# A change to a kernel

A Trainium2 kernel in Tile. Each change is traced through the code before it is run; then its result is given, and at the end why.

## The inputs

From the reference program:

~~~python
kernel_name = 'mk_adj_resnorm_d2_adj_512_022de6'
def setup_inputs(seed: int = 0):
    np.random.seed(seed)
    _w = jnp.asarray
    def _rec_inputs():
        import jax
        import jax.numpy as jnp
        _gk = jax.random.key(seed)
        x = -0.0002928 + 1 * jax.random.normal(jax.random.fold_in(_gk, 1), (32, 512, 512), jnp.float32)
        _w = (1.0 + jnp.arange(512, dtype=jnp.float32)) ** -0.5
        _w = _w / _w.mean()
        _pij = jnp.clip(0.03125 * _w[:, None] * _w[None, :], 0.0, 1.0)
        _a = jax.random.uniform(jax.random.fold_in(_gk, 2), (512, 512)) < _pij
        _a = jnp.logical_or(_a, jnp.eye(512, dtype=bool))
        _af = _a.astype(jnp.float32)
        adj = _af
        return x, adj
    x, adj = _rec_inputs()
    def _L0_gnn_setup():
        import jax, jax.numpy as jnp
        import numpy as np
        B, N, D = (4, 2048, 512)
        H, HD = (8, 64)
        key = jax.random.key(seed)
        ks = jax.random.split(key, 6)
        x = jax.random.normal(ks[0], (B, N, D), dtype=jnp.float32)
        adj = (jax.random.uniform(ks[1], (N, N)) < 0.1).astype(jnp.float32)
        adj = jnp.maximum(adj, jnp.eye(N, dtype=jnp.float32))
        s = 0.02
        Wq = jax.random.normal(ks[2], (D, H * HD), dtype=jnp.float32) * s
        Wk = jax.random.normal(ks[3], (D, H * HD), dtype=jnp.float32) * s
        Wv = jax.random.normal(ks[4], (D, H * HD), dtype=jnp.float32) * s
        bq = jnp.zeros((H * HD,), dtype=jnp.float32)
        bk = jnp.zeros((H * HD,), dtype=jnp.float32)
        bv = jnp.zeros((H * HD,), dtype=jnp.float32)
        return {'x': x, 'adj': adj, 'Wq': Wq, 'bq': bq, 'Wk': Wk, 'bk': bk, 'Wv': Wv, 'bv': bv}
    _L0_gnn_all = _L0_gnn_setup()
    _L0_gnn_in = {k: v for k, v in _L0_gnn_all.items() if k in ('Wq', 'bq', 'Wk', 'bk', 'Wv', 'bv', )}
    del _L0_gnn_all
    def _L1_gnn_setup():
        import jax, jax.numpy as jnp
        import numpy as np
        B, N, F_IN, F_OUT = (16, 2048, 512, 512)
        key = jax.random.key(seed)
        k1, k2, k3 = jax.random.split(key, 3)
        x = jax.random.normal(k1, (B, N, F_IN), dtype=jnp.float32)
        adj = jax.random.uniform(k2, (N, N), dtype=jnp.float32)
        bound = np.sqrt(6.0 / F_OUT)
        weight = jax.random.uniform(k3, (F_IN, F_OUT), dtype=jnp.float32, minval=-bound, maxval=bound)
        bias = jnp.zeros((F_OUT,), dtype=jnp.float32)
        return {'x': x, 'adj': adj, 'weight': weight, 'bias': bias}
    _L1_gnn_all = _L1_gnn_setup()
    _L1_gnn_in = {k: v for k, v in _L1_gnn_all.items() if k in ('weight', 'bias', )}
    del _L1_gnn_all
    return {
        "x": x,
        "adj": adj,
        "L0_gnn_Wq": _L0_gnn_in["Wq"],
        "L0_gnn_bq": _L0_gnn_in["bq"],
        "L0_gnn_Wk": _L0_gnn_in["Wk"],
        "L0_gnn_bk": _L0_gnn_in["bk"],
        "L0_gnn_Wv": _L0_gnn_in["Wv"],
        "L0_gnn_bv": _L0_gnn_in["bv"],
        "L1_gnn_weight": _L1_gnn_in["weight"],
        "L1_gnn_bias": _L1_gnn_in["bias"],
    }
~~~

## The kernel

This version passes the check below.

~~~python
from contextlib import ExitStack
import concourse.bass as bass
import concourse.tile as tile
from concourse import mybir
from concourse.bass import ts
from concourse.masks import make_identity
from concourse._compat import with_exitstack
F32 = mybir.dt.float32
I32 = mybir.dt.int32
U8 = mybir.dt.uint8
F32R = mybir.dt.float32r
AF = mybir.ActivationFunctionType
ALU = mybir.AluOpType
AX = mybir.AxisListType
P = 128
H = 8
HD = 64
EPS = 1e-5
MASKED = -1e9
FAR = 255.0
TINY = 1.1754943508222875e-38
CUT = 60.0
INV_LOW, INV_HIGH = 1e-25, 1e25
DEG_LOW, DEG_HIGH = 1e-12, 1e12
class InOrder:
    def __init__(self, tc, engine):
        self.tc, self.engine = tc, engine
    def __getattr__(self, name):
        op = getattr(self.engine, name)
        def pinned(*args, **kwargs):
            return self.tc.keep_in_program_order(op(*args, **kwargs))
        return pinned
@with_exitstack
def unshifted(
    ctx: ExitStack,
    tc: tile.TileContext,
    x: bass.AP,
    adj: bass.AP,
    Wq: bass.AP,
    bq: bass.AP,
    Wk: bass.AP,
    bk: bass.AP,
    Wv: bass.AP,
    bv: bass.AP,
    W1: bass.AP,
    b1: bass.AP,
    out: bass.AP,
):
    nc = tc.nc
    B, N, D = x.shape
    NT = N // P
    DT = D // P
    G = H // 2
    SCALE = 1.0 / HD**0.5
    tensor, vector, scalar, gpsimd = (InOrder(tc, e) for e in (nc.tensor, nc.vector, nc.scalar, nc.gpsimd))
    consts = ctx.enter_context(tc.tile_pool(name="consts", bufs=1))
    acts = ctx.enter_context(tc.tile_pool(name="acts", bufs=2))
    work = ctx.enter_context(tc.tile_pool(name="work", bufs=2))
    small = ctx.enter_context(tc.tile_pool(name="small", bufs=3))
    ps_mm = ctx.enter_context(tc.tile_pool(name="ps_mm", bufs=3, space=bass.MemoryType.PSUM))
    ps_sc = ctx.enter_context(tc.tile_pool(name="ps_sc", bufs=2, space=bass.MemoryType.PSUM))
    ps_av = ctx.enter_context(tc.tile_pool(name="ps_av", bufs=1, space=bass.MemoryType.PSUM))
    HALF = N // 2
    X = {}
    XT = consts.tile([P, 7, 2, HALF], F32, name="xT")
    def load_x(b, j):
        if b == 0 and j == 1:
            X[b, j] = work.tile([P, 8, DT, 32], F32, name="x1", tag="e", bufs=6)
        else:
            X[b, j] = acts.tile([P, 8, DT, 32], F32, name="x", bufs=1)
        for q in range(4):
            nc.sync.dma_start(
                X[b, j][32 * q : 32 * (q + 1)],
                x[b, ts(j, HALF), ts(q, P)].rearrange("(k s) (t r) -> s k t r", s=32, r=32),
            )
    def turn(b, j):
        vector.transpose(
            XT[:, 2 * j : 2 * j + 2].rearrange("p i u (k s) -> p (i u) k s", s=32),
            X.pop((b, j)).rearrange("p k t r -> p t k r"),
        )
        if j == 0 and b:
            load_x(b, 1)
    def combine(b, at):
        to, a, c = ((4, 2, 0), (5, 3, 4), (6, 3, 2), (2, 5, 1))[at]
        engine = gpsimd if b else vector
        engine.tensor_tensor(XT[:, to], XT[:, a], XT[:, c], ALU.subtract)
    R = {}
    def load_residual(b):
        if b < B - 2:
            t = acts.tile([P, NT, D], F32, name="xr", tag="zT", bufs=1)
            R[b] = [t[:, i, :] for i in range(NT)]
        elif b == B - 2:
            R[b] = [XT[:, i].rearrange("p u o -> p (u o)") for i in range(NT)]
        else:
            t = [acts.tile([P, 2, D], F32, name="xr2", tag="kq", bufs=5) for _ in range(2)]
            R[b] = [t[i // 2][:, i % 2, :] for i in range(NT)]
        for i in range(NT):
            nc.sync.dma_start(R[b][i], x[b, ts(i, P), :])
    def load_parts(w, name, engine):
        t = consts.tile([P, 7, 2, HALF], F32, name=name)
        for i in range(2):
            for q in range(4):
                engine.dma_start(
                    t[32 * q : 32 * (q + 1), 2 * i : 2 * i + 2].rearrange("r j u o -> r (j u) o"),
                    w[ts(q, P), ts(i, HALF)].rearrange("(t r) o -> r t o", r=32),
                )
        return t
    def weigh_part(t, engine, at):
        to, a, c, op = (
            (4, 2, 3, ALU.add), (5, 4, 0, ALU.subtract), (6, 0, 2, ALU.subtract), (2, 1, 5, ALU.subtract)
        )[at]
        engine.tensor_tensor(t[:, to], t[:, a], t[:, c], op)
    def weigh(t, engine):
        for at in range(4):
            weigh_part(t, engine, at)
    def load_row(v, name, engine):
        t = consts.tile([P, v.shape[0]], F32, name=name)
        engine.dma_start(t, bass.AP(tensor=v.tensor, offset=v.offset, ap=[[0, P], [1, v.shape[0]]]))
        return t
    def load_column(v, name):
        t = consts.tile([P, DT], F32, name=name)
        nc.sync.dma_start(t, v.rearrange("(t p) -> p t", p=P))
        return t
    load_x(0, 0)
    load_x(0, 1)
    wv = load_parts(Wv, "wv", nc.scalar)
    bv_r = load_row(bv, "bv_r", nc.scalar)
    bk_c = load_column(bk, "bk_c")
    bq_c = load_column(bq, "bq_c")
    wk = load_parts(Wk, "wk", nc.sync)
    wq = load_parts(Wq, "wq", nc.sync)
    adj_sb = acts.tile([P, NT, N], F32, name="yT")
    nc.sync.dma_start(adj_sb, adj.rearrange("(t p) o -> p t o", p=P))
    w1 = consts.tile([P, 7, 2, HALF], F32, name="w1")
    for i in range(2):
        nc.sync.dma_start(
            w1[:, 2 * i : 2 * i + 2].rearrange("p j u o -> p (j u) o"),
            W1[:, ts(i, HALF)].rearrange("(t p) o -> p t o", p=P),
        )
    b1_r = load_row(b1, "b1_r", nc.sync)
    ident = consts.tile([P, P], F32, name="ident")
    make_identity(nc, ident)
    minus_half = consts.tile([P, NT], F32, name="minus_half")
    gpsimd.memset(minus_half, -0.5)
    half = consts.tile([P, NT], F32, name="half")
    gpsimd.memset(half, 0.5)
    sel = consts.tile([P, 2, 32], F32, name="sel")
    gpsimd.memset(sel, 0.0)
    for c in range(2):
        gpsimd.memset(sel[:, c, c : c + 1], 1.0)
    FINE = consts.tile([P, B], F32, name="fine")
    maskT = consts.tile([P, NT, N], U8, name="maskT")
    adjT = consts.tile([P, NT, N], F32R, name="adjT")
    dis = consts.tile([P, NT], F32, name="dis")
    lost = consts.tile([P, NT], F32, name="lost")
    def adjacency(m):
        p = ps_mm.tile([P, N], F32, name="mm")
        for n in range(NT):
            tensor.transpose(p[:, ts(n, P)], adj_sb[:, n, ts(m, P)], ident)
        vector.tensor_scalar(maskT[:, m, :], p, 0.0, FAR, op0=ALU.is_equal, op1=ALU.mult)
        vector.tensor_copy(adjT[:, m, :], p)
        off = work.tile([P, N], F32, name="off", tag="e", bufs=6)
        vector.tensor_tensor(off, p, adjT[:, m, :], ALU.not_equal)
        vector.tensor_reduce(lost[:, m : m + 1], off, AX.X, ALU.add)
    deg = consts.tile([P, NT], F32, name="deg")
    rdeg = consts.tile([P, NT], F32, name="rdeg")
    eps2 = consts.tile([P, NT], F32, name="eps2")
    plain = consts.tile([P, NT], F32, name="plain")
    def degrees():
        vector.tensor_reduce(deg, adj_sb, AX.X, ALU.add)
        safe = consts.tile([P, NT], F32, name="safe")
        vector.tensor_scalar(safe, deg, DEG_LOW, None, op0=ALU.max)
        gpsimd.tensor_tensor(dis, safe, minus_half, ALU.pow)
        gpsimd.tensor_tensor(rdeg, safe, half, ALU.pow)
        vector.tensor_scalar(eps2, safe, EPS, None, op0=ALU.mult)
        vector.tensor_scalar(plain, deg, DEG_LOW, None, op0=ALU.is_gt)
        vector.scalar_tensor_tensor(plain, deg, DEG_HIGH, plain, op0=ALU.is_lt, op1=ALU.mult)
    KQ, V = {}, {}
    bias = consts.tile([P, 2, DT], F32, name="bias")
    step = consts.tile([P, 2, 2], F32, name="step")
    def biases():
        vector.tensor_copy(bias[:, 0], bk_c)
        vector.tensor_scalar(bias[:, 1], bq_c, SCALE, None, op0=ALU.mult)
        vector.tensor_sub(step, bias[:, :, 2:], bias[:, :, :2])
    def value_biases():
        vector.tensor_sub(bv_r[:, HALF:], bv_r[:, HALF:], bv_r[:, :HALF])
    def seven(multiply, first, middle, out):
        t = {}
        def piece(k, i, j):
            p = ps_mm.tile([P, 2, HALF], F32, name="mm")
            multiply(p, i, j)
            if k == 0:
                t["e1"] = work.tile([P, 2, HALF], F32, name="e1", bufs=1)
                first(t["e1"], p)
            elif k == 1:
                vector.tensor_add(out(0, 0), t["e1"], p)
            elif k == 2:
                t["u1"] = t["e1"]
                vector.tensor_add(t["u1"], t["e1"], p)
            elif k == 3:
                t["u2"] = work.tile([P, 2, HALF], F32, name="u2", bufs=1)
                middle(t["u2"], t["u1"], p)
            elif k == 4:
                vector.tensor_add(out(1, 1), t["u2"], p)
                vector.tensor_add(t["u1"], t["u1"], p)
            elif k == 5:
                vector.tensor_sub(out(1, 0), t["u2"], p)
            elif k == 6:
                vector.tensor_add(out(0, 1), t["u1"], p)
        order = [(0, 0), (1, 1), (5, 5), (6, 6), (4, 4), (3, 2), (2, 3)]
        return [(2.1, piece, (k, *args)) for k, args in enumerate(order)]
    def values_of(b):
        def multiply(p, i, j):
            for r in range(2):
                for u in range(2):
                    tensor.matmul(
                        p[:, r, :], XT[:, j, u, ts(r, P)], wv[:, i, u, :],
                        start=u == 0, stop=u == 1,
                    )
        def first(e1, p):
            V[b] = acts.tile([P, NT, D], F32, name="v")
            vector.tensor_add(e1, p, bv_r[:, None, :HALF].to_broadcast([P, 2, HALF]))
        def middle(u2, u1, p):
            vector.tensor_add(u2, u1, p)
            vector.tensor_add(u2, u2, bv_r[:, None, HALF:].to_broadcast([P, 2, HALF]))
        def out(i, j):
            return V[b][:, 2 * j : 2 * j + 2, ts(i, HALF)]
        return seven(multiply, first, middle, out)
    def keys_and_queries(b, r):
        def multiply(p, i, j):
            for c, w in enumerate((wk, wq)):
                for u in range(2):
                    tensor.matmul(
                        p[:, c, :], w[:, i, u, ts(r, P)], XT[:, j, u, :],
                        start=u == 0, stop=u == 1,
                    )
        def first(e1, p):
            for g in (r, r + 2):
                KQ[b, g] = acts.tile([P, 2, N], F32, name="kq", bufs=5)
            for c in range(2):
                scalar.activation(e1[:, c], p[:, c], AF.Identity, bias=bias[:, c, r : r + 1], scale=1.0)
        def middle(u2, u1, p):
            for c in range(2):
                vector.scalar_tensor_tensor(
                    u2[:, c], u1[:, c], step[:, c, r : r + 1], p[:, c], op0=ALU.add, op1=ALU.add
                )
        def out(i, j):
            return KQ[b, r + 2 * i][:, :, ts(j, HALF)]
        return seven(multiply, first, middle, out)
    def turns(b):
        return [(0, turn, (b, 0))], [(0, turn, (b, 1))] + [(0, combine, (b, k)) for k in range(4)]
    E, ACC, AV, SM, YT, HI, LO = {}, {}, {}, {}, {}, {}, {}
    def scores(s):
        b, g, jj = s
        E[s] = [work.tile([P, 2, N], F32, name="e", bufs=6) for _ in range(2)]
        for l in range(2):
            j = 2 * jj + l
            e = E[s][l]
            p = ps_sc.tile([P, 2, N], F32, name="sc")
            for k in range(2):
                r = slice(k * HD, (k + 1) * HD)
                tensor.matmul(p[:, k, :], KQ[b, g][r, 0, ts(j, P)], KQ[b, g][r, 1, :], start=True, stop=True)
            vector.scalar_tensor_tensor(
                e, p, CUT, maskT[:, j, None, :].to_broadcast([P, 2, N]), op0=ALU.min, op1=ALU.subtract
            )
            scalar.activation(e, e, AF.Exp)
    def accumulate(s):
        b, g, jj = s
        n = 2 * ORDER.index(g) + jj
        a = None
        if b == B - 1:
            if n in (2, 6, 7):
                a = XT[:, 0:2] if n == 7 else XT[:, 4:6]
                a = a.rearrange("p k u o -> p k (u o)")
            elif n == 3:
                a = acts.tile([P, 2, N], F32, name="acc3", tag="kq", bufs=5)
        if a is None and (jj == 0 or b == B - 1):
            a = work.tile([P, 2, N], F32, name="acc", bufs=2)
        if a is not None:
            ACC.setdefault((b, g), []).append(a)
            gpsimd.tensor_add(a, E[s][0], E[s][1])
        else:
            for l in range(2):
                gpsimd.tensor_add(ACC[b, g][0], ACC[b, g][0], E[s][l])
    def values(s):
        b, g, jj = s
        e = E.pop(s)
        if jj == 0:
            AV[b, g] = ps_av.tile([P, N], F32, name="av")
        av = AV[b, g]
        for l in range(2):
            j = 2 * jj + l
            for k in range(2):
                tensor.matmul(
                    av[k * HD : (k + 1) * HD, :], V[b][:, j, ts(2 * g + k, HD)], e[l][:, k, :],
                    start=j == 0, stop=j == NT - 1,
                )
        if jj == 0:
            return
        yb = work.tile([P, 4, NT, 32], F32, name="yb", bufs=1)
        vector.transpose(
            yb.rearrange("p l i s -> p i l s"), av.rearrange("p (i r l) -> p i l r", i=NT, l=4)
        )
        if g == ORDER[0]:
            YT[b] = acts.tile([P, NT, D], F32, name="yT")
        for q in range(4):
            nc.sync.dma_start(
                YT[b][:, :, (4 * g + q) * 32 : (4 * g + q + 1) * 32],
                yb[32 * q : 32 * (q + 1)],
            )
    def sums(b, c):
        p = ps_mm.tile([P, N], F32, name="mm")
        for q in range(4):
            parts = ACC[b, ORDER[2 * c + q // 2]]
            for k, a in enumerate(parts):
                tensor.matmul(
                    p[32 * q : 32 * (q + 1), :], sel[:, c, :], a[:, q % 2, :],
                    start=k == 0, stop=k == len(parts) - 1,
                )
        if c == 0:
            SM[b] = work.tile([P, N], F32, name="sT", bufs=1)
            if b < B - 1:
                scalar.copy(SM[b], p)
            else:
                vector.tensor_scalar(SM[b], p, 1e-36, None, op0=ALU.max)
        else:
            vector.scalar_tensor_tensor(SM[b], p, 1e-36, SM[b], op0=ALU.max, op1=ALU.add)
    def statistics(y, mv):
        st = small.tile([P, 6], F32, name="st")
        vector.bn_stats(st, y)
        vector.bn_aggr(mv, st)
    def roots(mv, eps):
        k = mv.shape[1]
        ve = small.tile([P, k], F32, name="ve")
        if eps is None:
            vector.tensor_scalar(ve, mv[:, :, 1], EPS, None, op0=ALU.add)
        else:
            vector.tensor_tensor(ve, mv[:, :, 1], eps, ALU.add)
        low = small.tile([P, k], F32, name="nmu")
        vector.tensor_scalar(low, mv[:, :, 0], -1.0, None, op0=ALU.mult)
        rstd = small.tile([P, k], F32, name="rstd")
        gpsimd.tensor_tensor(rstd, ve, minus_half[:, :k], ALU.pow)
        add = small.tile([P, k], F32, name="add")
        gpsimd.tensor_tensor(add, low, rstd, ALU.mult)
        return rstd, add
    def finish(b):
        t = {}
        def inverse(cs):
            sT = SM[b]
            p = ps_mm.tile([P, NT, 2, 2, 32], F32, name="mm")
            for i in range(NT):
                tensor.transpose(p[:, i].rearrange("p a k r -> p (a k r)"), sT[:, ts(i, P)], ident)
            if cs[0] == 0:
                t["inv"] = small.tile([P, NT, H], F32, name="inv")
            inv = t["inv"].rearrange("p i (a c k) -> p i a c k", a=2, c=2)
            for c in cs:
                vector.reciprocal(inv[:, :, :, c], p[:, :, :, :, c])
        def judge():
            inv = t["inv"].rearrange("p i h -> p (i h)")
            low = small.tile([P, NT * H], F32, name="low")
            vector.tensor_scalar(low, inv, INV_LOW, None, op0=ALU.is_gt)
            vector.scalar_tensor_tensor(low, inv, INV_HIGH, low, op0=ALU.is_lt, op1=ALU.mult)
            vector.tensor_reduce(FINE[:, b : b + 1], low, AX.X, ALU.add)
        def add(i):
            y = YT[b][:, i, :]
            vector.tensor_mul(
                y.rearrange("p (h d) -> p h d", h=H), y.rearrange("p (h d) -> p h d", h=H),
                t["inv"][:, i, :, None].to_broadcast([P, H, HD]),
            )
            gpsimd.tensor_add(y, y, R[b][i])
        def add_half(i, c):
            y = YT[b][:, i, :].rearrange("p (a c k d) -> p a c k d", a=2, c=2, k=2)
            r = R[b][i].rearrange("p (a c q) -> p a c q", a=2, c=2)
            inv = t["inv"][:, i, :].rearrange("p (a c k) -> p a c k", a=2, c=2)
            for a in range(2):
                vector.tensor_mul(
                    y[:, a, c], y[:, a, c], inv[:, a, c, :, None].to_broadcast([P, 2, HD])
                )
            to = y[:, :, c].rearrange("p a k d -> p a (k d)")
            gpsimd.tensor_add(to, to, r[:, :, c])
        def measure(i):
            if i == 0:
                t["mv"] = small.tile([P, NT, 2], F32, name="mv")
            statistics(YT[b][:, i, :], t["mv"][:, i, :])
        def root():
            t["rstd"], t["add"] = roots(t["mv"], None)
        def norm(i):
            if i == 0:
                if b < B - 1:
                    HI[b], LO[b] = (acts.tile([P, NT, D], F32R, name=k, bufs=1) for k in ("hi", "lo"))
                    LO[b] = [LO[b][:, k, :] for k in range(NT)]
                else:
                    HI[b] = acts.tile([P, NT, D], F32R, name="hi2", tag="v")
                    lo = [acts.tile([P, 2, D], F32R, name="lo2", tag="kq", bufs=5) for _ in range(2)]
                    LO[b] = [lo[k // 2][:, k % 2, :] for k in range(NT)]
            x1 = YT[b][:, i, :]
            scalar.activation(
                x1, x1, AF.Identity, bias=t["add"][:, i : i + 1], scale=t["rstd"][:, i : i + 1]
            )
            scalar.activation(HI[b][:, i, :], x1, AF.Copy, scale=dis[:, i : i + 1])
        def split(i):
            x1 = YT[b][:, i, :]
            vector.scalar_tensor_tensor(
                LO[b][i], x1, dis[:, i : i + 1], HI[b][:, i, :], op0=ALU.mult, op1=ALU.subtract
            )
            gpsimd.tensor_add(x1, x1, b1_r)
        def grow(i):
            x1 = YT[b][:, i, :]
            scalar.activation(x1, x1, AF.Copy, scale=rdeg[:, i : i + 1])
        def block(f):
            return [(0, f, (i,)) for i in range(NT)]
        return dict(
            early=[(0.6, inverse, ((0,),))] + [(0, add_half, (i, 0)) for i in range(NT)],
            late=[(0.6, inverse, ((1,),))] + [(0, add_half, (i, 1)) for i in range(NT)],
            inverse=[(0.6, inverse, ((0, 1),))], add=block(add), measure=block(measure), root=[(0, root, ())],
            judge=[(0, judge, ())], norm=block(norm), split=block(split), grow=block(grow),
        )
    def weave(side, main):
        out, done = [], 0
        for k, piece in enumerate(main):
            due = len(side) * (k + 1) // len(main)
            out += side[done:due] + [piece]
            done = due
        return out + side[done:]
    def convolve(b):
        t = {}
        last = b == B - 1
        def first(d):
            p = ps_mm.tile([P, N], F32, name="mm")
            for m in range(NT):
                tensor.matmul(p, HI[b][:, m, ts(d, P)], adjT[:, m, :], start=m == 0, stop=False)
                tensor.matmul(p, LO[b][m][:, ts(d, P)], adjT[:, m, :], start=False, stop=m == NT - 1)
            take(d, p, scalar.copy)
        def block(m):
            if m == 0:
                t["p"] = [ps_sc.tile([P, 2, N], F32, name="sc") for _ in range(2)]
            for d in range(DT):
                p = t["p"][d // 2][:, d % 2]
                tensor.matmul(p, HI[b][:, m, ts(d, P)], adjT[:, m, :], start=m == 0, stop=False)
                tensor.matmul(p, LO[b][m][:, ts(d, P)], adjT[:, m, :], start=False, stop=m == NT - 1)
        def unload(d):
            take(d, t["p"][d // 2][:, d % 2], vector.tensor_copy if d % 2 else scalar.copy)
        def take(d, p, copy):
            if d == 0:
                t["z"] = acts.tile([P, 4, 2, HALF], F32, name="zT", bufs=1)
            i, u = divmod(d, 2)
            z = t["z"].rearrange("p (j i) u n -> p j i u n", i=2)
            copy(z[:, :, i, u], p.rearrange("p (j n) -> p j n", j=2))
        def slot(k):
            return t["z"][:, k] if k < 4 else t["parts"][:, k - 4]
        def combine(at):
            if at == 0:
                t["parts"] = acts.tile([P, 3, 2, HALF], F32, name="parts", tag="hi", bufs=1)
            to, a, c = ((4, 2, 0), (5, 3, 4), (6, 3, 2), (2, 5, 1))[at]
            engine = vector if last and at < 2 else gpsimd
            engine.tensor_tensor(slot(to), slot(a), slot(c), ALU.subtract)
        def of(tile, i, j):
            return tile[:, 2 * j : 2 * j + 2, ts(i, HALF)]
        def second(k, i, j):
            p = ps_mm.tile([P, 2, HALF], F32, name="mm")
            for r in range(2):
                for u in range(2):
                    tensor.matmul(
                        p[:, r, :], slot(j)[:, u, ts(r, P)], w1[:, i, u, :], start=u == 0, stop=u == 1
                    )
            if k == 0:
                tags = dict(tag="lo", bufs=1) if b < B - 3 or b == B - 2 else dict(tag="v")
                t["y"] = acts.tile([P, NT, D], F32, name="y", **tags)
                t["e1"] = work.tile([P, 2, HALF], F32, name="e1", bufs=1)
                scalar.copy(t["e1"], p)
            y = t["y"]
            if k == 0:
                vector.tensor_add(of(y, 0, 0), of(YT[b], 0, 0), p)
            elif k == 1:
                vector.tensor_add(of(y, 0, 0), of(y, 0, 0), p)
            elif k == 2:
                vector.tensor_add(t["e1"], t["e1"], p)
                gpsimd.tensor_add(of(y, 0, 1), of(YT[b], 0, 1), t["e1"])
            elif k == 3:
                t["u2"] = work.tile([P, 2, HALF], F32, name="u2", bufs=1)
                vector.tensor_add(t["u2"], t["e1"], p)
                gpsimd.tensor_add(of(y, 1, 0), of(YT[b], 1, 0), t["u2"])
                gpsimd.tensor_add(of(y, 1, 1), of(YT[b], 1, 1), t["u2"])
            elif k == 4:
                vector.tensor_add(of(y, 0, 1), of(y, 0, 1), p)
            elif k == 5:
                vector.tensor_sub(of(y, 1, 0), of(y, 1, 0), p)
            elif k == 6:
                vector.tensor_add(of(y, 0, 1), of(y, 0, 1), p)
                vector.tensor_add(of(y, 1, 1), of(y, 1, 1), p)
        def measure(n):
            if n == 0:
                t["mv"] = small.tile([P, NT, 2], F32, name="mv2")
            statistics(t["y"][:, n, :], t["mv"][:, n, :])
        def root(n, k):
            t[n] = roots(t["mv"][:, n : n + k], eps2[:, n : n + k])
        def store(n, at):
            y = t["y"][:, n, :]
            rstd, add = (a[:, n - at : n - at + 1] for a in t[at])
            if last and n == NT - 1:
                vector.tensor_scalar(y, y, rstd, add, op0=ALU.mult, op1=ALU.add)
            else:
                scalar.activation(y, y, AF.Identity, bias=add, scale=rstd)
            nc.sync.dma_start(out[b, ts(n, P), :], y)
        order = [(0, 0), (1, 1), (5, 5), (6, 6), (2, 3), (3, 2), (4, 4)]
        return dict(
            first=[(2.1, first, (d,)) for d in range(DT)],
            block=[(2.1, block, (m,)) for m in range(NT)],
            unload=[(0, unload, (d,)) for d in range(DT)],
            parts=[(0, combine, (k,)) for k in range(4)],
            second=[(2.1, second, (k, *args)) for k, args in enumerate(order)],
            measure=[(0, measure, (n,)) for n in range(NT)],
            root=[(0, root, (0, NT))],
            store=[(0, store, (n, 0)) for n in range(NT)],
            roots=[(0, root, (n, 2)) for n in (0, 2)],
            stores=[(0, store, (n, n - n % 2)) for n in range(NT)],
        )
    def run(pieces, share=1.0):
        due = share * sum(c for c, _, _ in pieces)
        done = 0
        while pieces and (done < due or share == 1.0):
            c, f, args = pieces.pop(0)
            f(*args)
            done += c
    ORDER = (0, 2, 1, 3)
    blocks = [(b, g) for b in range(B) for g in ORDER]
    S = len(blocks)
    weigh(wv, gpsimd)
    run(sum(turns(0), []))
    weigh(wk, gpsimd)
    scalar.activation(wq[:, :4], wq[:, :4], AF.Copy, scale=SCALE)
    first = values_of(0)
    run(first[:2])
    value_biases()
    biases()
    if B > 1:
        load_x(1, 0)
    run(first[2:])
    masks = [(0, adjacency, (m,)) for m in range(NT)]
    first = keys_and_queries(0, 0)
    run(first[:1])
    weigh(wq, vector)
    run(first[1:])
    run(weave(masks, keys_and_queries(0, 1)))
    one, two = turns(1)
    run(one)
    side, rest, held = [], [], None
    for k in range(S + 1):
        b, at = divmod(k, G)
        if at == 1:
            run(side)
            if b:
                load_residual(b - 1)
            if b + 2 < B:
                load_x(b + 2, 0)
            if b + 1 < B:
                main, kq = values_of(b + 1) + keys_and_queries(b + 1, 0), keys_and_queries(b + 1, 1)
                turn0, turn1 = turns(b + 2) if b + 2 < B else ([], [])
                main += kq[:5]
            if b == 0:
                w1_parts = [(0, weigh_part, (w1, gpsimd, i)) for i in range(4)]
                side = main[:7] + [(0, degrees, ())] + weave(w1_parts, main[7:]) + turn0 + kq[5:] + turn1
            elif b < B - 1:
                f, c = finish(b - 1), convolve(b - 1)
                norm, split, grow = f["norm"], f["split"], f["grow"]
                add, measure = f["add"], f["measure"]
                beside = {
                    0: rest[:1], 1: rest[1:2], 2: rest[2:3], 4: rest[3:4], 5: rest[4:5] + f["inverse"],
                    6: rest[5:6] + add[:2], 7: rest[6:] + add[2:], 9: measure[:2], 10: measure[2:3],
                    11: measure[3:] + f["root"], 12: f["judge"], 13: norm[:2], 14: norm[2:3] + split[:1],
                    15: norm[3:] + split[1:2], 16: split[2:3], 17: split[3:], 18: turn0,
                }
                side = sum(([piece] + beside.get(i, []) for i, piece in enumerate(main)), [])
                side += c["first"] + c["parts"] + grow + kq[5:] + turn1[:1]
                if b < B - 2:
                    s = c["second"]
                    side += s[:1] + turn1[1:2] + s[1:4] + turn1[2:3] + s[4:5] + turn1[3:4]
                    side += s[5:6] + c["measure"][:1] + turn1[4:] + s[6:] + c["measure"][1:2]
                    rest = c["measure"][2:] + c["root"] + c["store"]
                else:
                    held = c
            else:
                f, c = finish(b - 1), convolve(b - 1)
                s, norm, split = held["second"], f["norm"], f["split"]
                side = s[:1] + f["inverse"] + s[1:2] + f["add"][:2] + s[2:3] + f["add"][2:] + s[3:4] + f["measure"][:2]
                side += s[4:5] + f["measure"][2:] + f["root"] + s[5:6] + f["judge"] + held["measure"][:2] + s[6:]
                spread = norm[:2] + held["measure"][2:3] + split[:1] + norm[2:3] + held["measure"][3:] + split[1:2]
                spread += held["root"] + norm[3:] + split[2:] + held["store"]
                side += [(0.5, *piece[1:]) for piece in spread] + c["first"] + c["parts"] + f["grow"]
        if k < S:
            scores((*blocks[k], 0))
        if k:
            values((*blocks[k - 1], 0))
            values((*blocks[k - 1], 1))
            if k % 2 == 0:
                sums(blocks[k - 1][0], (k - 1) % G // 2)
        if k < S:
            accumulate((*blocks[k], 0))
            scores((*blocks[k], 1))
            accumulate((*blocks[k], 1))
        if k == 0:
            run(two)
        if k == S - 2:
            load_residual(B - 1)
            last = finish(B - 1)
        if k == S - 1:
            run(last["early"])
        run(side, 1.0 / (G - (at - 1) % G))
    f, e = last, convolve(B - 1)
    s, norm, split, block, add = c["second"], f["norm"], f["split"], e["block"], f["late"][1:]
    run(s[:2] + f["late"][:1] + add[:2] + s[2:3] + add[2:] + s[3:4] + f["measure"] + f["root"] + s[4:5])
    run(norm[:2] + s[5:6] + split[:1] + block[:1] + norm[2:3] + split[1:2] + s[6:] + block[1:2])
    run(norm[3:] + split[2:3] + block[2:3] + split[3:] + block[3:] + f["judge"])
    count = small.tile([P, 1], F32, name="count")
    more = small.tile([P, 1], F32, name="more")
    ones = small.tile([P, 1], F32, name="ones")
    bad = small.tile([1, 1], I32, name="bad")
    vector.tensor_reduce(count, FINE, AX.X, ALU.add)
    vector.tensor_reduce(more, lost, AX.X, ALU.add)
    vector.tensor_sub(count, count, more)
    vector.tensor_reduce(more, plain, AX.X, ALU.add)
    vector.tensor_add(count, count, more)
    vector.memset(ones, 1.0)
    run(e["unload"] + e["parts"] + f["grow"])
    s, tail = e["second"], c["measure"] + c["root"] + c["store"]
    run(s[:1] + tail[:1] + s[1:2] + tail[1:2] + s[2:3] + tail[2:3] + s[3:4] + tail[3:5] + s[4:5])
    p = ps_mm.tile([1, 1], F32, name="mm")
    tensor.matmul(p, count, ones, start=True, stop=True)
    vector.tensor_scalar(bad, p, -1.0, float(P * B * NT * H + N), op0=ALU.mult, op1=ALU.add)
    run(s[5:6] + e["measure"][:2] + e["roots"][:1] + tail[5:7] + s[6:] + e["measure"][2:] + e["roots"][1:])
    run(e["stores"][:2] + tail[7:] + e["stores"][2:])
    return nc.values_load(bad, min_val=0, max_val=P * B * NT * H + N * N + N)
@with_exitstack
def general(
    ctx: ExitStack,
    tc: tile.TileContext,
    x: bass.AP,
    adj: bass.AP,
    Wq: bass.AP,
    bq: bass.AP,
    Wk: bass.AP,
    bk: bass.AP,
    Wv: bass.AP,
    bv: bass.AP,
    W1: bass.AP,
    b1: bass.AP,
    out: bass.AP,
):
    nc = tc.nc
    B, N, D = x.shape
    NT = N // P
    DT = D // P
    SCALE = 1.0 / HD**0.5
    consts = ctx.enter_context(tc.tile_pool(name="consts", bufs=1))
    acts = ctx.enter_context(tc.tile_pool(name="acts", bufs=2))
    work = ctx.enter_context(tc.tile_pool(name="work", bufs=3))
    small = ctx.enter_context(tc.tile_pool(name="small", bufs=4))
    ps_mm = ctx.enter_context(tc.tile_pool(name="ps_mm", bufs=2, space=bass.MemoryType.PSUM))
    ps_sc = ctx.enter_context(tc.tile_pool(name="ps_sc", bufs=2, space=bass.MemoryType.PSUM))
    ps_tr = ctx.enter_context(tc.tile_pool(name="ps_tr", bufs=2, space=bass.MemoryType.PSUM))
    ps_av = ctx.enter_context(tc.tile_pool(name="ps_av", bufs=2, space=bass.MemoryType.PSUM))
    X = {}
    def load_x(b):
        X[b] = acts.tile([P, NT, D], F32, name="x")
        nc.sync.dma_start(X[b], x[b].rearrange("(t p) d -> p t d", p=P))
    def load_weight(w, name, pool=consts):
        t = pool.tile([P, DT, w.shape[1]], F32, name=name)
        nc.sync.dma_start(t, w.rearrange("(t p) o -> p t o", p=P))
        return t
    def load_row(v, name):
        t = consts.tile([P, v.shape[0]], F32, name=name)
        nc.sync.dma_start(t, bass.AP(tensor=v.tensor, offset=v.offset, ap=[[0, P], [1, v.shape[0]]]))
        return t
    def load_column(v, name):
        t = consts.tile([P, DT], F32, name=name)
        nc.sync.dma_start(t, v.rearrange("(t p) -> p t", p=P))
        return t
    load_x(0)
    wq = load_weight(Wq, "wq")
    wk = load_weight(Wk, "wk")
    bk_c = load_column(bk, "bk_c")
    bq_c = load_column(bq, "bq_c")
    wv = load_weight(Wv, "wv")
    bv_r = load_row(bv, "bv_r")
    adj_sb = load_weight(adj, "ob", acts)
    w1 = load_weight(W1, "w1")
    b1_r = load_row(b1, "b1_r")
    ident = consts.tile([P, P], F32, name="ident")
    make_identity(nc, ident)
    minus_half = consts.tile([P, NT], F32, name="minus_half")
    nc.gpsimd.memset(minus_half, -0.5)
    bq_s = consts.tile([P, DT], F32, name="bq_s")
    nc.vector.tensor_scalar(bq_s, bq_c, SCALE, None, op0=ALU.mult)
    mask = consts.tile([P, NT, N], F32, name="mask")
    nc.vector.tensor_scalar(mask, adj_sb, 0.0, MASKED, op0=ALU.is_equal, op1=ALU.mult)
    naT = consts.tile([P, NT, N], F32, name="naT")
    def norm_adj():
        deg = consts.tile([P, NT], F32, name="deg")
        nc.vector.tensor_reduce(deg, adj_sb, AX.X, ALU.add)
        pos = consts.tile([P, NT], F32, name="pos")
        nc.vector.tensor_scalar(pos, deg, 0.0, None, op0=ALU.is_gt)
        safe = consts.tile([P, NT], F32, name="safe")
        nc.vector.tensor_scalar(safe, deg, TINY, None, op0=ALU.max)
        root = consts.tile([P, NT], F32, name="root")
        nc.gpsimd.tensor_tensor(root, safe, minus_half, ALU.pow)
        dis = consts.tile([P, NT], F32, name="dis")
        nc.vector.tensor_mul(dis, root, pos)
        for n in range(NT):
            nc.vector.tensor_scalar(adj_sb[:, n, :], adj_sb[:, n, :], dis[:, n : n + 1], None, op0=ALU.mult)
        for m in range(NT):
            p = ps_mm.tile([P, N], F32, name="mm")
            for n in range(NT):
                nc.tensor.transpose(p[:, ts(n, P)], adj_sb[:, n, ts(m, P)], ident)
            nc.vector.tensor_scalar(naT[:, m, :], p, dis[:, m : m + 1], None, op0=ALU.mult)
    QT, KT, V = {}, {}, {}
    def project(b):
        xb = X[b]
        xT = acts.tile([P, DT, N], F32, name="xT", bufs=1)
        for d in range(DT):
            p = ps_mm.tile([P, N], F32, name="mm")
            for n in range(NT):
                nc.tensor.transpose(p[:, ts(n, P)], xb[:, n, ts(d, P)], ident)
            nc.scalar.copy(xT[:, d, :], p)
        QT[b] = acts.tile([P, DT, N], F32, name="qT")
        KT[b] = acts.tile([P, DT, N], F32, name="kT")
        V[b] = acts.tile([P, NT, D], F32, name="v")
        for w, bias, scale, to in ((wk, bk_c, 1.0, KT[b]), (wq, bq_s, SCALE, QT[b])):
            for o in range(DT):
                p = ps_mm.tile([P, N], F32, name="mm")
                for d in range(DT):
                    nc.tensor.matmul(p, w[:, d, ts(o, P)], xT[:, d, :], start=d == 0, stop=d == DT - 1)
                nc.scalar.activation(to[:, o, :], p, AF.Identity, bias=bias[:, o : o + 1], scale=scale)
        for n in range(NT):
            p = ps_mm.tile([P, D], F32, name="mm")
            for d in range(DT):
                nc.tensor.matmul(p, xT[:, d, ts(n, P)], wv[:, d, :], start=d == 0, stop=d == DT - 1)
            nc.vector.tensor_add(V[b][:, n, :], p, bv_r)
    E, ET, SUMS, AV, X1 = {}, {}, {}, {}, {}
    def scores(s):
        b, i, h = s
        r = slice((h % 2) * HD, (h % 2 + 1) * HD)
        p = ps_sc.tile([P, N], F32, name="sc")
        nc.tensor.matmul(p, QT[b][r, h // 2, ts(i, P)], KT[b][r, h // 2, :], start=True, stop=True)
        neg = work.tile([P, N], F32, name="neg")
        low = small.tile([P, 1], F32, name="low")
        nc.vector.tensor_tensor_reduce(
            neg, p, mask[:, i, :], scale=-1.0, scalar=3.4028234663852886e38, op0=ALU.add, op1=ALU.min, accum_out=low
        )
        if h == 0:
            SUMS[b, i] = small.tile([P, H], F32, name="sums")
        E[s] = work.tile([P, N], F32, name="e", bufs=4)
        nc.scalar.activation(
            E[s], neg, AF.Exp, bias=low, scale=-1.0, accum_out=SUMS[b, i][:, h : h + 1]
        )
    def turn(s):
        e = E.pop(s)
        p = ps_tr.tile([P, NT, P], F32, name="tr")
        for j in range(NT):
            nc.tensor.transpose(p[:, j, :], e[:, ts(j, P)], ident)
        ET[s] = work.tile([P, NT, P], F32, name="eT")
        if s[2] % 2:
            nc.vector.tensor_copy(ET[s], p)
        else:
            nc.scalar.copy(ET[s], p)
    def layer_norm(to, y):
        st = small.tile([P, 6], F32, name="st")
        nc.vector.bn_stats(st, y)
        mv = small.tile([P, 2], F32, name="mv")
        nc.vector.bn_aggr(mv, st)
        ve = small.tile([P, 1], F32, name="ve")
        nc.vector.tensor_scalar(ve, mv[:, 1:2], EPS, None, op0=ALU.add)
        rstd = small.tile([P, 1], F32, name="rstd")
        nc.gpsimd.tensor_tensor(rstd, ve, minus_half[:, 0:1], ALU.pow)
        nc.vector.tensor_scalar(to, y, mv[:, 0:1], rstd, op0=ALU.subtract, op1=ALU.mult)
    def values(s):
        b, i, h = s
        if h == 0:
            AV[b, i] = ps_av.tile([P, H, HD], F32, name="av")
        av = AV[b, i]
        et = ET.pop(s)
        for j in range(NT):
            nc.tensor.matmul(
                av[:, h, :], et[:, j, :], V[b][:, j, ts(h, HD)], start=j == 0, stop=j == NT - 1
            )
        if h < H - 1:
            return
        inv = small.tile([P, H], F32, name="inv")
        nc.vector.reciprocal(inv, SUMS.pop((b, i)))
        y = work.tile([P, D], F32, name="y")
        nc.vector.tensor_mul(
            y.rearrange("p (h d) -> p h d", h=H), av, inv[:, :, None].to_broadcast([P, H, HD])
        )
        nc.gpsimd.tensor_add(y, y, X[b][:, i, :])
        if i == 0:
            X1[b] = acts.tile([P, NT, D], F32, name="x1")
        layer_norm(X1[b][:, i, :], y)
    def convolve(b):
        x1 = X1.pop(b)
        zT = acts.tile([P, DT, N], F32, name="zT", bufs=1)
        for d in range(DT):
            p = ps_mm.tile([P, N], F32, name="mm")
            for m in range(NT):
                nc.tensor.matmul(p, x1[:, m, ts(d, P)], naT[:, m, :], start=m == 0, stop=m == NT - 1)
            nc.scalar.copy(zT[:, d, :], p)
        ob = acts.tile([P, NT, D], F32, name="ob")
        for n in range(NT):
            xb1 = work.tile([P, D], F32, name="xb1", bufs=2)
            nc.gpsimd.tensor_add(xb1, x1[:, n, :], b1_r)
            p = ps_mm.tile([P, D], F32, name="mm")
            for d in range(DT):
                nc.tensor.matmul(p, zT[:, d, ts(n, P)], w1[:, d, :], start=d == 0, stop=d == DT - 1)
            y = work.tile([P, D], F32, name="y")
            nc.vector.tensor_add(y, p, xb1)
            layer_norm(ob[:, n, :], y)
        nc.sync.dma_start(out[b].rearrange("(t p) d -> p t d", p=P), ob)
    steps = [(b, i, h) for b in range(B) for i in range(NT) for h in range(H)]
    S = len(steps)
    PER = NT * H
    project(0)
    norm_adj()
    for k in range(S + 3):
        if k < S:
            b, at = divmod(k, PER)
            if at == PER // 2 and b + 1 < B:
                project(b + 1)
            scores(steps[k])
        if 2 <= k < S + 2:
            turn(steps[k - 2])
        if k >= 3:
            values(steps[k - 3])
            b, at = divmod(k - 3, PER)
            if at == 0 and b + 1 < B:
                load_x(b + 1)
            if at == 8 and b:
                convolve(b - 1)
    convolve(B - 1)
def kernel_body(tc: tile.TileContext, *args: bass.AP):
    bad = unshifted(tc, *args)
    with tc.If(bad > 0):
        general(tc, *args)
_INS = [
    "x",
    "adj",
    "L0_gnn_Wq",
    "L0_gnn_bq",
    "L0_gnn_Wk",
    "L0_gnn_bk",
    "L0_gnn_Wv",
    "L0_gnn_bv",
    "L1_gnn_weight",
    "L1_gnn_bias",
]
_OUTS = [((32, 512, 512), "float32")]
def kernel(**inputs):
    import numpy as _np
    import concourse.bacc as _bacc
    import concourse.tile as _tile
    from concourse import mybir as _mybir
    from concourse.bass_utils import run_bass_kernel_spmd as _run
    nc = _bacc.Bacc("TRN2", target_bir_lowering=False, num_devices=1)
    arrays, args = {}, []
    for name in _INS:
        a = _np.ascontiguousarray(inputs[name])
        arrays[f"in_{name}_dram"] = a
        args.append(nc.dram_tensor(f"in_{name}_dram", a.shape, _mybir.dt.from_np(a.dtype), kind="ExternalInput").ap())
    for i, (shape, dtype) in enumerate(_OUTS):
        dt = _mybir.dt.from_np(_np.dtype(dtype))
        args.append(nc.dram_tensor(f"out_{i}_dram", shape, dt, kind="ExternalOutput").ap())
    with _tile.TileContext(nc) as tc:
        kernel_body(tc, *args)
    r = _run(nc, [arrays], core_ids=[0])
    got = tuple(r.results[0][f"out_{i}_dram"] for i in range(len(_OUTS)))
    return got[0]
~~~

## The check

Each version is built for the chip and then run in the instruction-level simulator with its race detector on. The run must end, and the outputs must be finite and agree with the reference within bounds. A version can fail by a data race, a semaphore race, a deadlock, NaN or inf, wrong values, a read of memory that it has not written, or a refusal by the build. The simulator fills memory that was never written with NaN and refuses most reads of bytes that still belong to an earlier tile. Tile gives a tile its slot at its first write; tiles of one tag take their slots in the order in which the code first writes them, while other ready work may be reordered; a deadlock over slots is found when the kernel is built.

## Change 1, to the kernel above

~~~diff
--- before.py
+++ after.py
@@ -442,7 +442,7 @@
             take(d, t["p"][d // 2][:, d % 2], vector.tensor_copy if d % 2 else scalar.copy)
         def take(d, p, copy):
             if d == 0:
-                t["z"] = acts.tile([P, 4, 2, HALF], F32, name="zT", bufs=1)
+                t["z"] = XT[:, :4] if last else acts.tile([P, 4, 2, HALF], F32, name="zT", bufs=1)
             i, u = divmod(d, 2)
             z = t["z"].rearrange("p (j i) u n -> p j i u n", i=2)
             copy(z[:, :, i, u], p.rearrange("p (j n) -> p j n", j=2))
@@ -450,7 +450,7 @@
             return t["z"][:, k] if k < 4 else t["parts"][:, k - 4]
         def combine(at):
             if at == 0:
-                t["parts"] = acts.tile([P, 3, 2, HALF], F32, name="parts", tag="hi", bufs=1)
+                t["parts"] = XT[:, 4:] if last else acts.tile([P, 3, 2, HALF], F32, name="parts", tag="hi", bufs=1)
             to, a, c = ((4, 2, 0), (5, 3, 4), (6, 3, 2), (2, 5, 1))[at]
             engine = vector if last and at < 2 else gpsimd
             engine.tensor_tensor(slot(to), slot(a), slot(c), ALU.subtract)
@@ -581,12 +581,15 @@
                     held = c
             else:
                 f, c = finish(b - 1), convolve(b - 1)
-                s, norm, split = held["second"], f["norm"], f["split"]
-                side = s[:1] + f["inverse"] + s[1:2] + f["add"][:2] + s[2:3] + f["add"][2:] + s[3:4] + f["measure"][:2]
-                side += s[4:5] + f["measure"][2:] + f["root"] + s[5:6] + f["judge"] + held["measure"][:2] + s[6:]
-                spread = norm[:2] + held["measure"][2:3] + split[:1] + norm[2:3] + held["measure"][3:] + split[1:2]
-                spread += held["root"] + norm[3:] + split[2:] + held["store"]
-                side += [(0.5, *piece[1:]) for piece in spread] + c["first"] + c["parts"] + f["grow"]
+                s, norm, split, add = held["second"], f["norm"], f["split"], f["add"]
+                ending = {
+                    S - 3: s[:1] + f["inverse"] + s[1:2] + add[:2] + s[2:3] + add[2:],
+                    S - 2: s[3:4] + f["measure"][:2] + s[6:] + f["measure"][2:] + f["root"] + f["judge"],
+                    S - 1: s[4:5] + norm[:3] + split[:1] + s[5:6] + norm[3:] + split[1:],
+                    S: [],
+                }
+        if k == S - 1:
+            load_residual(B - 1)
         if k < S:
             scores((*blocks[k], 0))
         if k:
@@ -600,17 +603,20 @@
             accumulate((*blocks[k], 1))
         if k == 0:
             run(two)
-        if k == S - 2:
-            load_residual(B - 1)
+        if k >= S - 3:
+            run(ending[k])
+        else:
+            run(side, 1.0 / (G - (at - 1) % G))
+        if k == S - 1:
             last = finish(B - 1)
-        if k == S - 1:
             run(last["early"])
-        run(side, 1.0 / (G - (at - 1) % G))
-    f, e = last, convolve(B - 1)
-    s, norm, split, block, add = c["second"], f["norm"], f["split"], e["block"], f["late"][1:]
-    run(s[:2] + f["late"][:1] + add[:2] + s[2:3] + add[2:] + s[3:4] + f["measure"] + f["root"] + s[4:5])
-    run(norm[:2] + s[5:6] + split[:1] + block[:1] + norm[2:3] + split[1:2] + s[6:] + block[1:2])
-    run(norm[3:] + split[2:3] + block[2:3] + split[3:] + block[3:] + f["judge"])
+    end, e = last, convolve(B - 1)
+    s, first, norm, split, block, add = c["second"], c["first"], end["norm"], end["split"], e["block"], end["late"][1:]
+    run(first[:1] + end["late"][:1] + add[:2] + first[1:2] + add[2:] + first[2:3] + end["measure"][:2] + first[3:])
+    run(end["measure"][2:] + end["root"] + c["parts"] + f["grow"] + held["measure"] + s[:1] + norm[:1] + s[1:2])
+    run(norm[1:2] + split[:1] + s[2:3] + block[:1] + norm[2:3] + split[1:2] + s[3:4] + block[1:2] + norm[3:])
+    run(split[2:3] + s[4:5] + block[2:3] + split[3:] + block[3:] + e["unload"] + e["parts"] + s[5:] + end["grow"])
+    run(held["root"] + end["judge"])
     count = small.tile([P, 1], F32, name="count")
     more = small.tile([P, 1], F32, name="more")
     ones = small.tile([P, 1], F32, name="ones")
@@ -621,14 +627,13 @@
     vector.tensor_reduce(more, plain, AX.X, ALU.add)
     vector.tensor_add(count, count, more)
     vector.memset(ones, 1.0)
-    run(e["unload"] + e["parts"] + f["grow"])
     s, tail = e["second"], c["measure"] + c["root"] + c["store"]
-    run(s[:1] + tail[:1] + s[1:2] + tail[1:2] + s[2:3] + tail[2:3] + s[3:4] + tail[3:5] + s[4:5])
+    run(s[:1] + held["store"] + tail[:1] + s[1:2] + tail[1:2] + s[2:3] + tail[2:3] + s[3:4] + tail[3:5] + s[4:5])
     p = ps_mm.tile([1, 1], F32, name="mm")
     tensor.matmul(p, count, ones, start=True, stop=True)
     vector.tensor_scalar(bad, p, -1.0, float(P * B * NT * H + N), op0=ALU.mult, op1=ALU.add)
     run(s[5:6] + e["measure"][:2] + e["roots"][:1] + tail[5:7] + s[6:] + e["measure"][2:] + e["roots"][1:])
-    run(e["stores"][:2] + tail[7:] + e["stores"][2:])
+    run(tail[7:] + e["stores"])
     return nc.values_load(bad, min_val=0, max_val=P * B * NT * H + N * N + N)
 @with_exitstack
 def general(
~~~

### Trace

1. The hunks in order.
 - `take`: `t["z"]` becomes `XT[:, :4]` for the last batch, replacing an `acts` tile of tag `zT`.
 - `combine`: `t["parts"]` becomes `XT[:, 4:]` for the last batch, replacing a tile of tag `hi`.
 - The `b == B - 1` arm: one evenly shared `side` becomes the dict `ending`, keyed by k. It reschedules held `second` (batch 29) and `finish(30)`, touching tags `hi`, `lo`, `yT`, `e1`, `u2`, `mm`.
 - `load_residual(B - 1)` moves from the end of k = S - 2 to the start of k = S - 1 (tag `kq`).
 - The loop end: `run(ending[k])` for k >= S - 3; `last = finish(B - 1)` is made at S - 1.
 - After the loop: `first`, `parts` and `second` of convolve(30), `grow` of finish(30), held measure/root/store, and `finish(31)` are interleaved anew.
 - The tail: `unload` and `parts` of convolve(31) move earlier; the stores are reordered.

2. Constants: B = 32, NT = 4, G = 4, S = 128, HALF = 256. `at == 1` with b = 31 happens at k = 125 = S - 3, so `ending` exists at its first use, with keys 125, 126, 127 and 128. At 128, at = 0 and `ending[128]` is empty. No missing key and no missing name: `held` is set at k = 121 (b = 30) to convolve(29), and `c` and `f` at k = 125 are convolve(30) and finish(30).

3. Shapes and content of the XT views. `XT` is `[P, 7, 2, HALF]` F32, so `XT[:, :4]` is `[P, 4, 2, 256]` and `XT[:, 4:]` is `[P, 3, 2, 256]`, the same shapes and dtype as the tiles they replace. `slot(k)` indexes 0..3 and 0..2. Is XT still in use when `e["unload"]` writes it?
 - R[30] lives in XT[:, 0:4], and is read by `add`, all in `ending[125]`.
 - ACC n = 2 (k = 125) and n = 6 (k = 127) use XT[:, 4:6], and n = 7 uses XT[:, 0:2]. These are read by `sums` at k = 126 and k = 128.
 - `e["unload"]` comes after the loop, so it follows all of these in program order, and Tile orders overlapping accesses to the one tile.
 This closes with `sums(blocks[k - 1][0], (k - 1) % G // 2)` at k = 128.

4. Tag `kq`, 5 slots. Order of first writes: KQ31 for g 0, 2, 1, 3, then acc3 (k = 125), then two `xr2`, then two `lo2`. At k = 127 the KQ tiles of g = 0 and g = 2 were last read by the scores of k = 124 and 125, and acc3 by the sums at k = 126. The `xr2` loads have free slots, and `lo2` follows the scores of k = 126 and 127. No cycle here.

5. Tag `hi`, 1 slot. HI[30] is first written in `norm[:3]` at k = 127, and needs the parts of convolve(29) released. The order list gives j = 5 for piece 2, j = 6 for piece 3, j = 4 for piece 6; pieces 4 and 5 use j = 3 and j = 2. In `ending`, pieces 2, 3 and 6 come at k = 125, 126, 126, before `norm`. Piece 6 only adds into y blocks already begun by pieces 2 and 3, so running it before 4 and 5 leaves the sum unchanged up to rounding order. Closed.

6. Tag `yT`, 2 slots (`acts` has bufs=2). `adj_sb` and every `YT[b]` use it. `YT[b] = acts.tile([P, NT, D], F32, name="yT")` is reached in `values` when `g == ORDER[0]` and jj = 1. For b = 31 that is `values((*blocks[124], 1))`, at k = 125. At that moment YT29 and YT30 hold the two slots: YT30 is still in `finish(30)`. Who reads YT29 last? In `second`: piece 0 reads `of(YT[b], 0, 0)`, piece 2 `of(YT[b], 0, 1)`, and piece 3 `of(YT[b], 1, 0)` and `of(YT[b], 1, 1)`, the latter two on gpsimd. None of held's `second` runs before k = 125, because the arm of b = 30 only does `held = c`. So the slot of YT31 is free only after piece 3 of held.

7. Where is piece 3 now? `S - 2: s[3:4] + ...`, that is, in `run(ending[126])`, at the end of k = 126, after that iteration's `values`. In the earlier version the `side` total was 14.7 (s) + 0.6 + 7.5 (15 spread pieces at 0.5) + 8.4 (first) = 31.2. A quarter is 7.8. After s0, inverse, s1 and s2 the sum was 6.9, below 7.8, so s3 still ran at k = 125. The change has moved it one iteration later.

8. Does anything between the YT31 writes and piece 3 depend on those writes? At k = 125 `values` transposes into `yb` and issues four DMAs `YT[b][:, :, ...] <- yb[32 * q : ...]`. These wait for the YT31 slot. `yb` is `work.tile([P, 4, NT, 32], F32, name="yb", bufs=1)`: one slot, held until those DMAs have read it. At k = 126 `values((*blocks[125], 1))` (g = 2) makes the next `yb`, first written by `vector.transpose(yb..., av...)`. That instruction waits for the four DMAs.

9. Is that transpose ahead of piece 3 on the Vector queue? The k = 126 body is scores, values, sums, accumulate, then `run(ending[126])`. Piece 3 begins with `vector.tensor_add(t["u2"], t["e1"], p)`, and its gpsimd adds read `t["u2"]`. `vector` is an `InOrder` wrapper whose every call goes through `self.tc.keep_in_program_order`, so the scheduler may not lift piece 3's add over the transpose. The Trainium skill's PSUM page also gives the Vector queue as strict FIFO, so the chip does not lift it either.

10. The ring, then:
 - the k = 126 transpose waits for the `yb` slot;
 - the `yb` slot waits for the k = 125 DMAs into YT31;
 - these wait for the slot of YT29;
 - that waits for the gpsimd adds of held piece 3;
 - these wait for `u2` from the vector add of piece 3;
 - that stands behind the k = 126 transpose in the pinned Vector order.
 The cycle closes. Could YT31 take another slot? Only two exist, and YT30 is read by `add`, `measure`, `norm`, `split` and `second` of batch 30, later still. Could the k = 125 DMA be bypassed? It is the only reader that frees `yb`, and its destination has no address until the slot is free.

11. Does an ordinary batch show the same shape? For b < 30 the whole `second` of convolve(b - 1) lies in a `side` emptied by `run(side)` at the next `at == 1`, before that iteration's `values`. So YT[b-1] is done before YT[b+1] is first written. Only held `second` straddles that point, and only in the new arrangement does piece 3 fall past the second `yb`.

12. Remaining places, briefly. Held `store` now runs in the tail and keeps its `y` (tag `v`) alive until then, beside V[31]; `hi2` also uses tag `v`. That order is reached only after the loop, behind the cycle, so it is not needed for the verdict.

13. Weighing: the XT reuse and the `hi` and `kq` tags hold. The `yT`/`yb` ring is certain on every schedule that honours the pinned order, and it arises at k = 126, before any output of the last batches. Slots are assigned at the build, so a deadlock report there is the expected first failure.

Verdict before the run: it deadlocks (chance of passing: 4 in 100).

### Result

The version deadlocked.

~~~text
DeadlockException: Deadlock detected!
Tile yT_16894 (needed by I-16895, InstDMACopy from kernel.py::307) is waiting for a slot of tag 'yT' (without tag= or offset=, a tile's tag is its name) of pool 'acts' (bufs=2); all of that tag's slots are held by yT_15893, yT_16428.
Tile yb_16973 (needed by I-16974, InstStreamTranspose from kernel.py::31) is waiting for a slot of tag 'yb' (without tag= or offset=, a tile's tag is its name) of pool 'work' (bufs=1); all of that tag's slots are held by yb_16892.
Tile sc_17055 (needed by I-17056, InstMatmult from kernel.py::31) is waiting for a slot of tag 'sc' (without tag= or offset=, a tile's tag is its name) of pool 'ps_sc' (bufs=2); all of that tag's slots are held by sc_16994, sc_16999.
If the tiles on a line above must be live at the same time, raise bufs= for their tag or give some of them another tag.
  line 874, in kernel: with _tile.TileContext(nc) as tc:
~~~

## Trying a fix

Step 10 found this ring: in the message, yT_16894 is the tile of batch 31, refused a slot by two `yT` tiles, and yb_16973 is the next transpose's tile behind yb_16892. The sc_17055 line is a consequence. Held piece 3 must return to k = 125.

~~~diff
--- before.py
+++ after.py
@@ -584,6 +584,6 @@
                 s, norm, split, add = held["second"], f["norm"], f["split"], f["add"]
                 ending = {
-                    S - 3: s[:1] + f["inverse"] + s[1:2] + add[:2] + s[2:3] + add[2:],
-                    S - 2: s[3:4] + f["measure"][:2] + s[6:] + f["measure"][2:] + f["root"] + f["judge"],
+                    S - 3: s[:1] + f["inverse"] + s[1:2] + add[:2] + s[2:3] + add[2:] + s[3:4],
+                    S - 2: f["measure"][:2] + s[6:] + f["measure"][2:] + f["root"] + f["judge"],
                     S - 1: s[4:5] + norm[:3] + split[:1] + s[5:6] + norm[3:] + split[1:],
                     S: [],
~~~

Piece 3 now precedes the k = 126 transpose in Vector order, so the last reads of batch 29's `yT` tile no longer wait for it. A second fault could hide after the loop. Recounting tag `v` there gives `y` of batch 29 one slot and V[31], `hi2`, then `y` of batch 31 the other; three `rstd` slots also suffice, since held `store` precedes the last `root`. The pieces keep their data order, so a pass is likely. Chance of passing: 88 in 100.

The patched version passed the check.

The pass confirms that running held piece 3 at the end of k = 125 removes the deadlock, though the patched version was not run on a chip. The patch cures the fault by moving one piece; it adds no dependency or tile to the code, and the pinned order then puts the piece's Vector add ahead of the k = 126 transpose. It gives up only the delay of that piece to k = 126. "Held piece 3 must return to k = 125" is too strong: issuing it at k = 126 ahead of `values` would also break the ring.

## Why change 1 failed

The deciding rule is that a slot is freed only after its last reader, while `keep_in_program_order` holds a later Vector instruction behind an earlier one that waits for the slot. The first half comes from Tile's slot rule and the build's message, the second from the code. Before the change, the 7.8 share at k = 125 still ran piece 3 there, ahead of the next `yb` transpose.

On a chip. The build stops while the instructions are being ordered, so no program exists and nothing reaches a chip.

The trace in hindsight. The forecast before the run was right, and steps 6 to 10 decided it: the message prints the `yT` and `yb` links of the ring, and the Vector-order link comes from the code. Step 7's sums recount correctly.

Step 9 is false in "Piece 3 begins with `vector.tensor_add(t["u2"], t["e1"], p)`": `second` first issues four matmuls into `p`, and that add is its first Vector instruction. The ring is unaffected.

Step 9 also takes the effect of `keep_in_program_order` from its name, since its body is not printed; the result agrees.

Step 11 is false in one detail: `side` is already emptied at `at == 0`, where `1.0 / (G - (at - 1) % G)` is 1.0, and not by `run(side)` at the next `at == 1`. Its conclusion holds.

Step 12 left the `v` tag order in the tail unsettled. The failing run did not reach it; the patched version keeps that order and passed.

To carry over. When a change delays work in a kernel with pinned engine order, find the last reader of each tile in a full tag and check that it is issued before any instruction on its engines, or on those of its inputs, that waits, even through another full tag, for that slot.
